# A change to a kernel

A Trainium2 kernel in raw Bass. Each change is traced through the code before it is run; then its result is given, and at the end why.

## The inputs

From the reference program:

~~~python
kernel_name = 'mk_metaformer_d1_conv_nhwc256_r4_10b186'
~~~

The reference program's inputs, by name, type and shape:

~~~text
x: float32 [32, 16, 16, 64]
L0_conv_w_q: float32 [1, 1, 64, 256]
L0_conv_w_k: float32 [1, 1, 64, 256]
L0_conv_w_v: float32 [1, 1, 64, 256]
L0_conv_w_local: float32 [3, 3, 256, 256]
L0_conv_b_local: float32 [256]
L0_conv_w_out: float32 [1, 1, 256, 64]
L0_conv_b_out: float32 [64]
L0_ffn_Wg: float32 [64, 8]
L0_ffn_bg: float32 [8]
L0_ffn_W1: float32 [8, 64, 256]
L0_ffn_b1: float32 [8, 256]
L0_ffn_W2: float32 [8, 256, 64]
L0_ffn_b2: float32 [8, 64]
~~~

## The kernel

This version passes the check below. Parts that the changes do not touch are left out, as marked.

~~~python
import itertools
import numpy as np
import concourse.bass as bass
from concourse import mybir
from contextlib import ExitStack
F32 = mybir.dt.float32
F16 = mybir.dt.float16
U32 = mybir.dt.uint32
ACT = mybir.ActivationFunctionType
ALU = mybir.AluOpType
AX = mybir.AxisListType
B, HI, WI, C = 32, 16, 16, 64
HEADS, DK, WSZ = 8, 32, 8
HC = HEADS * DK
E, HID = 8, 256
P = 128
WT = WSZ * WSZ
NT = B * HI * WI // P
TG = 4
NG = NT // TG
# ... lines 21 to 25 left out
PADH = HI + 2
KH = HID // P
# ... lines 28 to 36 stand in the diff
REC = R_B2 + C // 2
F = C - 1
SLOTS = 22
REACH = 6
LANES = 16
GANG = 4
# ... lines 43 to 58 left out
def wait(eng, sem, value):
    if value > 0:
        eng.wait_ge(sem, value)
# ... lines 62 to 66 left out
LOADS = (0, QT // 2, QT, 2 * QT, 3 * QT, NT)
LAST = NG + 3
BATCH = [(2 * b, 2) for b in range(NG // 2)]
# ... lines 70 to 77 left out
PLANS = {b: STEADY for b in range(3)}
# ... lines 79 to 87 left out
def parts(b, step, g, u):
    slots = PLANS[b].get(step, ())
    return [k for k, slot in enumerate(slots if isinstance(slots, tuple) else (slots,)) if stats_slot(b) + slot == 4 * g + u]
def due(step, g, u):
    return [(b, k) for b in range(NB) for k in parts(b, step, g, u)]
EARLY = 5
FIRST = TG * (BATCH[EARLY][0] + BATCH[EARLY][1]) - CLS
# ... lines 95 to 107 stand in the diff
def tiles_of(b):
    return range(TG * BATCH[b][0], TG * (BATCH[b][0] + BATCH[b][1]))
def program(nc, x, w_qk, w_vh, w_v, w_local, b_local, w_out, b_out, wg, wg_last, w1, w1_last, b2, w2, cst, cst16, rows_hbm, out):
    ctx = ExitStack()
    with ctx:
        def sb(name, shape, dt=F32):
            return ctx.enter_context(nc.sbuf_tensor(name, shape, dt))
        def sem(name):
            return ctx.enter_context(nc.semaphore(name))
# ... lines 117 to 120 left out
        cst_sb = sb("cst_sb", [P, 6, CLS])
        seq16 = sb("seq16", [P, 2, P], F16)
        ones32 = sb("ones32", [P, CLS])
# ... lines 124 to 139 left out
        wrec = sb("wrec", [P, E, REC])
        wg_sb = sb("wg_sb", [P, E])
        wg_hl = sb("wg_hl", [P, 2, E], F16)
        x_sb = sb("x_sb", [P, NT, C])
        rowb = sb("rowb", [P, NT, ROW])
# ... lines 145 to 155 left out
        bt = sb("bt", [P, 2, TG * 2, P])
# ... lines 157 to 159 left out
        pn = sb("pn", [P, 2, HEADS * WT])
# ... lines 161 to 181 left out
        th = sb("th", [P, BT])
        cid = sb("cid", [P, BT])
        oh = sb("oh", [P, BT + 1, CLS], F16)
        rk = sb("rk", [P, BT + 1, CLS])
        pr_ = sb("pr_", [P, BT, CLS])
        cnt = sb("cnt", [P, CLS])
        posu = sb("posu", [P, NT], U32)
# ... lines 189 to 202 stand in the diff
        w1l = wl[:, E * (HID + C):E * (2 * HID + C)].rearrange("p (e n) -> p e n", e=E)
        rec16 = wrec[:].bitcast(F16)
        row16 = rowb[:].bitcast(F16)
        x1 = rowb[:, :, C:2 * C]
        def records(flat, first, count):
            return [flat[:, first + k * 2 * REC:first + (k + 1) * 2 * REC].rearrange("p (x r) -> p x r", x=2) for k in range(count)]
        zf = zs[:].rearrange("p b t a c -> p (b t a c)")
        xq = bd[:, :, :, 0]
        xw = bt[:, :, :, 0:C]
        xr = zf[:, 0:SLOTS * ROW].rearrange("p (s r) -> p s r", s=SLOTS)
        xt0 = SLOTS * ROW
        xtt = zf[:, xt0:xt0 + 3 * C].bitcast(F16).rearrange("p (s n) -> p s n", s=3)
# ... lines 215 to 227 stand in the diff
        wout_in = sem("wout_in")
        wloc_in = sem("wloc_in")
# ... lines 230 to 257 left out
        w1_ready = sem("w1_ready")
# ... lines 259 to 269 left out
        dots_done = sem("dots_done")
# ... lines 271 to 281 left out
        att_done = sem("att_done")
        y_ready = sem("y_ready")
        yt_done = sem("yt_done")
        x1_ready = sem("x1_ready")
# ... lines 286 to 300 left out
        route_step = sem("route_step")
        gap_ready = sem("gap_ready")
        tanh_ready = sem("tanh_ready")
        weights_ready = sem("weights_ready")
        class_ready = sem("class_ready")
        rank_done = sem("rank_done")
        rank_ready = sem("rank_ready")
        pos_ready = sem("pos_ready")
# ... lines 309 to 319 stand in the diff
        row_in = [sem(f"row_in{i}") for i in range(SLOTS)]
        xt3_done = sem("xt3_done")
# ... lines 322 to 325 left out
        ffn2_done = sem("ffn2_done")
        comb_step = sem("comb_step")
        comb_ready = sem("comb_ready")
        stored = [sem(f"stored{i}") for i in range(LANES)]
# ... lines 330 to 345 left out
        outb = [banks[4], banks[7]]
        vlb = [banks[4], banks[3], banks[4]]
        vltb = [banks[3], banks[4], banks[3]]
        def half(bank):
# ... lines 350 to 356 stand in the diff
            _, values = nc.values_load_multi_w_load_instructions(
                words, engines=[eng.engine], min_val=0, max_val=most,
                skip_runtime_bounds_check_because="the table is written on the chip from counts that lie in this range")
            return values
        @block.sync
        def _(sp):
            def load_x(k):
                tiles = slice(LOADS[k], LOADS[k + 1])
                sp.dma_start(x_sb[:, tiles, :], x_tiles[:, tiles, :]).then_inc(x_in[k], 16)
            load_x(0)
            sp.dma_start(wvTh[:], w_vh).then_inc(wv_in, 16)
            sp.dma_start(wvT[:], w_v).then_inc(wv_in, 16)
            load_x(1)
            sp.dma_start(rows[0:2, :], b_local.rearrange("(k n) -> k n", n=P)).then_inc(rows_in, 16)
            for k in range(2):
                sp.dma_start(rows[2:3, k * C:(k + 1) * C], b_out.unsqueeze(0)).then_inc(rows_in, 16)
            for k in range(2):
                sp.dma_start(wloc[:, k], w_local.rearrange("a b i o -> i (a b) o")[k * P:(k + 1) * P]).then_inc(wloc_in, 16)
            for k in range(2, len(LOADS) - 1):
                load_x(k)
            sp.dma_start(wg_sb[:], wg).then_inc(ffn_in, 16)
            sp.dma_start(wgl_sb[:], wg_last).then_inc(ffn_in, 16)
            sp.dma_start(wrec[:, :, R_W2:R_B2], w2).then_inc(ffn_in, 16)
            sp.wait_ge(cv_ready, 2)
            sp.dma_start(cv[C:P], cv[0:C]).then_inc(cv_in, 16)
# ... lines 382 to 409 stand in the diff
            nc.gpsimd.memset(ones32[:], 1.0).then_inc(ident_ready, 1)
            pool.wait_ge(pool_step, 1)
            nc.gpsimd.affine_select(out=ident[:], in_=ident[:], compare_op=ALU.not_equal, fill=1.0, base=0,
                                    pattern=[[-1, P]], channel_multiplier=1).then_inc(ident_ready, 1)
            pool.wait_ge(ident_ready, 2)
            nc.gpsimd.tensor_copy(ident16[:], ident[:]).then_inc(ident_ready, 1)
            for w in range(2):
                pool.wait_ge(ident_ready, 3 + w)
                nc.gpsimd.tensor_copy(sel16[:, w].rearrange("p (k a c) -> p k a c", k=2, c=WSZ),
                                      ident16[:].rearrange("p (a n c) -> p a n c", n=2, c=WSZ)[:, :, w].unsqueeze(1)
                                      .broadcast_to([P, 2, WSZ, WSZ])).then_inc(ident_ready, 1)
            for k in range(2):
                rows_k = slice(k * C, (k + 1) * C)
                pool.wait_ge(ident_ready, 5 + k)
                nc.gpsimd.tensor_copy(both16[rows_k], ident16[rows_k, rows_k].unsqueeze(1).broadcast_to([C, 2, C])).then_inc(ident_ready, 1)
# ... lines 425 to 433 stand in the diff
                if u == 1:
# ... lines 435 to 443 left out
            def normalise(g, u):
# ... lines 445 to 452 left out
                if u == 3:
                    wait(pool, xn_ready, at(g, 1, 0))
                    wait(pool, half_ready, at(g, 2, 2))
                    nc.gpsimd.tensor_tensor(hl[:, b, :, 1, :], xn[:, b], hl[:, b, :, 0, :], ALU.subtract).then_inc(norm_ready, 1)
# ... lines 457 to 462 left out
            def token_norm(b, part):
                n = TG * BATCH[b][1]
                lo, hi = tiles_of(b)[0], tiles_of(b)[-1] + 1
                me, qe, mo, qo = (st[:, lo:hi, k] for k in (1, 2, 4, 5))
                m, a, v, r = (vp[:, k, 0:n] for k in range(4))
# ... lines 468 to 474 stand in the diff
                    linked()
                    link(nc.gpsimd.tensor_tensor(a, a, a, ALU.mult))
                    linked()
                    link(nc.gpsimd.tensor_scalar(a, a, C / 4.0, C * EPS_T, ALU.mult, ALU.add))
                if part == 1:
# ... lines 480 to 499 left out
            def low_half(g):
                tiles = slice(g * TG, (g + 1) * TG)
                wait(pool, high2_ready, g + 1)
                nc.gpsimd.tensor_tensor(row16[:, tiles, C:C + F], xn2[:, g % 2, :, 0:F], row16[:, tiles, 0:F],
                                        ALU.subtract).then_inc(norm2_ready, 1)
            def fold_last(u):
                if u == 0:
                    pool.wait_ge(w1_in, 16 * 3)
                experts = slice(2 * u, 2 * u + 2)
                nc.gpsimd.tensor_tensor(w1s[:, experts], w1s[:, experts], w1l[:, experts], ALU.subtract).then_inc(w1_folded, 1)
            def send(b, k):
                t = tiles_of(b)[k]
                if k == 0:
                    wait(pool, pos_ready, b + 1)
                    wait(pool, weights_ready, b + 1)
# ... lines 515 to 522 stand in the diff
                for u in range(TG):
# ... lines 524 to 534 left out
                    if real(t):
# ... lines 536 to 540 left out
                        nc.gpsimd.tensor_tensor(pn[:, v % 2, :].rearrange("p (h j) -> p h j", h=HEADS), pe_[:, v % 2],
                                                rs[:, v % 2].unsqueeze(2).broadcast_to([P, HEADS, WT]), ALU.mult).then_inc(pn_ready, 1)
                    if is_step(g, 2):
                        fold_last(u)
            for u in range(1, TG):
# ... lines 546 to 564 stand in the diff
            act.dma_start(wo_h[:], w_out[0, 0].rearrange("(h d) o -> d h o", d=DK)).then_inc(wout_in, 16)
            act.dma_start(wo_sb[:], w_out[0, 0].rearrange("(k i) o -> i k o", i=P)).then_inc(wout_in, 16)
            act.dma_start(cst_sb[:], cst).then_inc(cst_in, 16)
            act.dma_start(seq16[:], cst16).then_inc(cst_in, 16)
# ... lines 569 to 573 left out
            def token_halves(b, k):
                tiles = tiles_of(b)
# ... lines 576 to 719 left out
            def rows_t(j):
# ... lines 721 to 729 stand in the diff
                nc.scalar.activation(hh[:, j % 2], hidb[j % 2][:].rearrange("p (q n) -> p q n", q=4), ACT.Gelu,
# ... lines 731 to 736 stand in the diff
            def link(ins):
# ... lines 738 to 740 left out
            rn = [0]
            def rstep(ins):
                rn[0] += 1
                ins.then_inc(route_step, 1)
                return rn[0]
            def rlink(ins):
                dve.wait_ge(route_step, rstep(ins))
# ... lines 748 to 801 left out
            def classes(b, part):
# ... lines 803 to 813 left out
                if part == 1:
                    dve.wait_ge(route_step, rn[0])
# ... lines 816 to 818 left out
                    nc.vector.scalar_tensor_tensor(signed, tied, 2.0, fall, ALU.mult, ALU.subtract).then_inc(gap_ready, 1)
# ... lines 820 to 822 left out
                    if b > 0 and BATCH[b][1] < BATCH[b - 1][1]:
                        rlink(nc.vector.memset(oh[:, n], 0.0))
                    nc.vector.tensor_tensor(oh[:, 0:n], c2.unsqueeze(2).broadcast_to([P, n, CLS]),
                                            cst_sb[:, 0].unsqueeze(1).broadcast_to([P, n, CLS]), ALU.is_equal).then_inc(class_ready, 1)
            def weights(b):
# ... lines 828 to 835 stand in the diff
                wait(dve, rank_ready, b + 1)
                if b == 0:
                    rstep(nc.vector.tensor_copy(cnt[:], cst_sb[:, 1]))
                dve.wait_ge(route_step, rn[0])
                rlink(nc.vector.tensor_tensor(pr_[:, 0:n], rk[:, 0:n], cnt[:].unsqueeze(1).broadcast_to([P, n, CLS]), ALU.add))
                rstep(nc.vector.tensor_tensor(cnt[:], cnt[:], rk[:, n], ALU.add))
                rlink(nc.vector.tensor_tensor(pr_[:, 0:n], pr_[:, 0:n], oh[:, 0:n], ALU.mult))
                with nc.allow_low_precision(reason="one term of each sum is not zero, and it is a whole number below 2 ** 24"):
                    nc.vector.tensor_reduce(posu[:, tiles], pr_[:, 0:n], axis=AX.X, op=ALU.add).then_inc(pos_ready, 1)
            def token_norm(b, part):
                n = TG * BATCH[b][1]
                lo, hi = tiles_of(b)[0], tiles_of(b)[-1] + 1
# ... lines 848 to 858 left out
                if part == 1:
# ... lines 860 to 866 left out
                    nc.vector.tensor_tensor(nm[:, lo:hi], m, rstd[:, lo:hi], ALU.mult).then_inc(ln2_ready, 1)
# ... lines 868 to 874 left out
            def low_half(g):
                tiles = slice(g * TG, (g + 1) * TG)
                dve.wait_ge(route_step, rn[0])
                wait(dve, norm2_ready, g)
                wait(dve, high2_ready, g + 1)
# ... lines 880 to 934 stand in the diff
                bank, first, n = (banks[5], 0, FIRST) if part == 0 else (outb[1], 2 * P, REST)
                nc.vector.tensor_copy(tbu[:, part * FIRST:part * FIRST + n], bank[0:3, first:first + n]).then_inc(table_ready, 1)
                dve.wait_ge(table_ready, part + 1)
            experts = [None, None]
            def take_weights(d, x):
                if x == 0:
# ... lines 941 to 955 stand in the diff
                if is_step(g, -1):
# ... lines 957 to 959 left out
                if is_step(g, 3):
                    dve.wait_ge(ffn_in, 16 * 3)
                    link(nc.vector.tensor_tensor(wg_sb[:], wg_sb[:], wgl_sb[:], ALU.subtract))
                    link(nc.vector.tensor_scalar(wg_sb[:], wg_sb[:], WS, None, ALU.mult))
# ... lines 964 to 969 stand in the diff
                        src = dots[v % 2][:].rearrange("p (h j) -> p h j", h=HEADS)
                        wait(dve, dots_done, at(t, TG, v + 1))
                        nc.vector.tensor_reduce(mx[:, v % 2], src, axis=AX.X, op=ALU.max).then_inc(mx_ready, 1)
                        wait(dve, mx_ready, at(t, TG, v + 1))
                        wait(dve, exp_ready, at(t, TG, v - 1))
                        nc.vector.tensor_tensor(sc[:, v % 2], src, mx[:, v % 2].unsqueeze(2).broadcast_to([P, HEADS, WT]),
                                                ALU.subtract).then_inc(sub_ready, 1)
                    t, v = tile(g, u - 1)
                    if real(t):
                        wait(dve, exp_ready, at(t, TG, v + 1))
                        nc.vector.reduce_sum(sm[:, v % 2], pe_[:, v % 2], axis=AX.X).then_inc(sum_ready, 1)
# ... lines 981 to 1039 left out
                    for b in range(NB):
# ... lines 1041 to 1056 left out
                        for k in parts(b, "weights", g, u):
                            weights(b)
                            if b == SHARED:
                                dve.wait_ge(att_done, NG)
                                dve.wait_ge(w1_ready, TG + 1)
                            if b >= SHARED:
                                for d in range(2 * (b - SHARED), 2 * (b - SHARED) + 2):
                                    take_weights(d, 0)
                                    take_weights(d, 1)
# ... lines 1066 to 1072 stand in the diff
                        normalise(nn, x_sb, 0)
                        dve.wait_ge(g_halves, 2)
                        nc.vector.tensor_tensor(g_lo[:], g32, g_hi[:], ALU.subtract).then_inc(g_ready, 1)
                    if is_step(g, 0) and u == 0:
# ... lines 1077 to 1120 stand in the diff
            def early_hold(n):
# ... lines 1122 to 1190 left out
            def second_xt(b, g):
                wait(pe, norm2_ready, groups(b)[-1] + 1)
                if b < LATE:
                    if real(sh(g, -2)):
                        wait(pe, x1_ready, at(sh(g, -2), 2, 2))
                else:
# ... lines 1197 to 1203 stand in the diff
            def gate_logits(b, g, u):
                n = TG * BATCH[b][1]
                wait(pe, xs2_ready, b + 1)
                if b < LATE and real(sh(g, -2)):
                    wait(pe, x1_ready, at(sh(g, -2), 2, 2 if u == 3 else 0))
# ... lines 1209 to 1383 left out
            def rows_t(j):
                wait(pe, row_in[j % SLOTS], 16 * (j // SLOTS + 1))
                wait(pe, xt3_ready, j - 1)
                flat = xr[:, j % SLOTS, 0:C].bitcast(F16)
                for m in HALVES:
                    last = nc.tensor.transpose(half(xtb[j % 2])[m, 0:P], flat[:, m], ident16[:])
                last.then_inc(xt3_done, 1)
            def ffn1(j):
# ... lines 1392 to 1397 stand in the diff
                for q in range(4):
# ... lines 1399 to 1405 left out
            def ffn2(j):
                wait(pe, comb_ready, j - 1)
# ... lines 1408 to 1413 stand in the diff
                wait(pe, gelu_ready, j + 1)
# ... lines 1415 to 1420 left out
                if j == TABLE:
                    pe.wait_ge(tb_ready, 2)
                    last = nc.tensor.transpose(outb[1][0:3, 2 * P:2 * P + REST], tb[0:REST, 0:3], ident[0:REST, 0:REST])
                last.then_inc(ffn2_done, 1)
# ... lines 1425 to 1434 left out
def kernel(**inputs):
# ... lines 1436 to 1442 left out
    laid.update((name, np.ascontiguousarray(inputs[name])) for name in _INS)
# ... lines 1444 to 1446 left out
        return np.concatenate([both, both], axis=0)
# ... lines 1448 to 1451 left out
    laid['w1_last'] = beside(np.broadcast_to(w1[-1:], w1.shape), np.zeros_like(b1))
    b2 = np.zeros((P, E, C), np.float32)
    b2[0] = b2[32] = inputs['L0_ffn_b2']
    laid['b2'] = b2
    laid['w2'] = np.asarray(inputs['L0_ffn_W2']).reshape(E, KH, P, C).transpose(2, 0, 1, 3).reshape(P, E, KH * C)
# ... lines 1457 to 1465 stand in the diff
    arrays, args = {}, []
    for name, a in laid.items():
# ... lines 1468 to 1474 stand in the diff
    return r.results[0]["out"].reshape(B, HI, WI, C)
~~~

## The check

Each version is built for the chip and then run in the instruction-level simulator with its race detector on. The run must end, and the outputs must be finite and agree with the reference within bounds. A version can fail by a data race, a semaphore race, a deadlock, NaN or inf, wrong values, a read of memory that it has not written, or a refusal by the build. The simulator fills memory that was never written with NaN and refuses most reads of bytes that still belong to an earlier tile.

## Change 1, to the kernel above

~~~diff
--- before.py
+++ after.py
@@ -28,9 +28,9 @@
 BT = 2 * TG
 CLS = E * (E - 1) // 2
 CAP = NT * P
-DYN = NT - 1
-BLOCKS = CLS + DYN
-NOROW = NT * P
+SEG = P + CAP
+DYN = NT
+BLOCKS = CLS - 1 + DYN
 ROW = 2 * C + 4
 R_W2 = KH * P
 R_B2 = R_W2 + KH * C
@@ -95,13 +95,18 @@
 REST = DYN - FIRST
 HEAD = 7
 TABLE = FIRST + 5
+SEAMS = CLS - 1
+MERGED = FIRST + SEAMS
+IDX, W0, W1, IDXU = range(2 * C, 2 * C + 4)
 def full_of(j):
     if j < FIRST:
         return j
-    return j - CLS if j >= FIRST + CLS else None
+    return j - SEAMS if j >= MERGED else None
 HALVES = (slice(0, C), slice(C, P))
 def block_of(d):
-    return d if d < FIRST else d + CLS
+    return d if d < FIRST else d + SEAMS
+def out_of(j):
+    return full_of(j)
 PAIR_OF = list(itertools.combinations(range(E), 2))
 def groups(b):
     return range(BATCH[b][0], BATCH[b][0] + BATCH[b][1])
@@ -189,14 +194,15 @@
         tbl = sb("tbl", [P, 9, CLS])
         took = sb("took", [P, CLS])
         full = sb("full", [P, CLS])
-        past = sb("past", [P, CLS], U32)
-        oidx = sb("oidx", [P, CLS], U32)
+        seam = sb("seam", [P, CLS])
+        oidx = sb("oidx", [P, REST], U32)
         tblu = sb("tblu", [P, 2, CLS], U32)
         tcol = sb("tcol", [P, 4])
         tb = sb("tb", [P, 8])
         tbu = sb("tbu", [3, DYN], U32)
         zrow = sb("zrow", [P, ROW])
-        lastu = sb("lastu", [1, CLS], U32)
+        fillu = sb("fillu", [1, CLS], U32)
+        seamu = sb("seamu", [1, CLS], U32)
         wl = wloc[:].rearrange("p k t o -> p (k t o)")
         w1s = wl[:, 0:E * HID].rearrange("p (e n) -> p e n", e=E)
         b2s = wl[:, E * HID:E * (HID + C)].rearrange("p (e c) -> p e c", e=E)
@@ -215,13 +221,13 @@
         ob = bt[:].rearrange("p b t j -> p (b t j)")[:, 0:LANES * C].rearrange("p (s c) -> p s c", s=LANES)
         af = aa[:].rearrange("p b a t -> p (b a t)")
         hh = af[:, 0:2 * 4 * P].rearrange("p (s q n) -> p s q n", s=2, q=4)
-        wcur = (records(x_sb[:].rearrange("p t c -> p (t c)"), 0, 4) + records(wl, 0, 5) + records(af, 2 * 4 * P, 3)
+        wcur = (records(x_sb[:].rearrange("p t c -> p (t c)"), 0, 4) + records(wl, 0, 5)
                 + records(bd[:].rearrange("p b t k j -> p (b t k j)"), 0, 2)
                 + [records(t[:].rearrange("p b h j -> p (b h j)"), 0, 1)[0] for t in (sc, pe_, pt)]
-                + records(pn[:].rearrange("p b n -> p (b n)"), 0, 1)
-                + records(rowb[:].rearrange("p t r -> p (t r)"), 0, 10))
+                + records(pn[:].rearrange("p b n -> p (b n)"), 0, 1))
         RING = len(wcur)
-        SENT_FROM = RING - 10
+        acc = af[:, 2 * 4 * P:2 * 4 * P + (REST + 1) * (C + 1)].rearrange("p (b c) -> p b c", b=REST + 1)
+        seamed = bt[:].rearrange("p b t j -> p (b t j)")[:, LANES * C:LANES * C + 2 * (C + 1)].rearrange("p (s c) -> p s c", s=2)
         banks = [ctx.enter_context(nc.psum_tensor(f"bank{i}", [P, 512], F32)) for i in range(8)]
         wqk_in = sem("wqk_in")
         wv_in = sem("wv_in")
@@ -309,11 +315,18 @@
         sent = [sem("sent_early"), sem("sent_late")]
         rows_set = sem("rows_set")
         filled = sem("filled")
-        last_ready = sem("last_ready")
+        fill_at = sem("fill_at")
+        seam_at = sem("seam_at")
+        tails_zero = sem("tails_zero")
+        acc_zero = sem("acc_zero")
+        acc_done = sem("acc_done")
+        slots_ready = sem("slots_ready")
+        idxf_ready = sem("idxf_ready")
+        second_ready = sem("second_ready")
+        begun = sem("begun")
         tb_ready = sem("tb_ready")
         power_in = sem("power_in")
         power_out = sem("power_out")
-        masked = sem("masked")
         gate_out_ready = sem("gate_out_ready")
         tb_done = sem("tb_done")
         table_ready = sem("table_ready")
@@ -350,7 +363,7 @@
             return bank[:, 0:256].bitcast(F16)
         def weights_of(j):
             if full_of(j) is None:
-                lo, hi = PAIR_OF[j - FIRST]
+                lo, hi = PAIR_OF[j - FIRST + 1]
                 return wrec[:, lo:hi + 1:hi - lo]
             return wcur[full_of(j) % RING]
         def values_of(eng, words, most):
@@ -382,28 +395,41 @@
             sp.dma_start(w1s, w1).then_inc(w1_in, 16)
             sp.dma_start(w1l, w1_last).then_inc(w1_in, 16)
             sp.dma_start(b2s, b2).then_inc(w1_in, 16)
-            sp.wait_ge(rows_set, 4)
-            sp.dma_start(rows_hbm.rearrange("(k n) r -> n k r", n=CAP)[0:P], zrow[:].unsqueeze(1).broadcast_to([P, CLS + 1, ROW])).then_inc(filled, 16)
+            sp.wait_ge(rows_set, 3)
+            sp.dma_start(rows_hbm[0:CLS * SEG].rearrange("(k n) r -> n k r", n=SEG)[0:P], zrow[:].unsqueeze(1).broadcast_to([P, CLS, ROW])).then_inc(filled, 16)
+            def zero_tails(classes):
+                for c in classes:
+                    if c == 0:
+                        sp.wait_ge(fill_at, 1)
+                    if c % GANG == 0:
+                        tails[:] = values_of(sp, fillu[0:1, c:c + GANG], CLS * SEG)
+                    sp.dma_start(rows_hbm[bass.ds(tails[c % GANG], P), :], zrow[:]).then_inc(tails_zero, 16)
+            tails = [None] * GANG
             for j in range(BLOCKS):
                 d, k = full_of(j), j - FIRST
                 if j == 0:
                     sp.wait_ge(table_ready, 1)
                     sp.wait_ge(sent[0], 16 * (FIRST + CLS))
                 if k == 0:
-                    sp.wait_ge(last_ready, 1)
+                    sp.wait_ge(seam_at, 1)
+                    sp.wait_ge(tails_zero, 16 * CLS)
                     sp.wait_ge(sent[1], 16 * (NT - FIRST - CLS))
                 if d == FIRST:
                     sp.wait_ge(table_ready, 2)
                 if d is None and k % GANG == 0:
-                    starts = values_of(sp, lastu[0:1, k:k + GANG], CLS * CAP - P)
+                    starts = values_of(sp, seamu[0:1, k + 1:min(k + 1 + GANG, CLS)], CLS * SEG)
                 if d is not None and (d - FIRST * (d >= FIRST)) % GANG == 0:
-                    starts = values_of(sp, tbu[2:3, d:min(d + GANG, FIRST if d < FIRST else DYN)], CLS * CAP)
+                    starts = values_of(sp, tbu[0:1, d:min(d + GANG, FIRST if d < FIRST else DYN)], CLS * SEG)
                 wait(sp, xt3_done, j - REACH + 1)
                 if j >= SLOTS:
                     i = j - SLOTS
-                    sp.wait_ge(stored[i % LANES], 16 * (i // LANES + 1))
+                    sp.wait_ge(comb_ready, i + 1)
+                    if i < FIRST:
+                        sp.wait_ge(stored[i % LANES], 16 * (i // LANES + 1))
                 start = starts[(d if d is not None and d < FIRST else k if d is None else d - FIRST) % GANG]
                 sp.dma_start(xr[:, j % SLOTS], rows_hbm[bass.ds(start, P), :]).then_inc(row_in[j % SLOTS], 16)
+                if FIRST - 14 <= j < FIRST:
+                    zero_tails(range(2 * (j - FIRST + 14), 2 * (j - FIRST + 15)))
         @block.gpsimd
         def _(pool):
             nc.gpsimd.memset(ident[:], 0.0).then_inc(pool_step, 1)
@@ -425,9 +451,8 @@
             pool.wait_ge(ident_ready, 7)
             nc.gpsimd.memset(xsp[:], 0.0).then_inc(zeroed, 1)
             nc.gpsimd.memset(half_pow[:], -0.5).then_inc(rows_set, 1)
-            nc.gpsimd.memset(zrow[:, 0:2 * C + 2], 0.0).then_inc(rows_set, 1)
-            nc.gpsimd.iota(zrow[:, 2 * C + 2:ROW].bitcast(U32), [[0, 2]], base=NOROW, channel_multiplier=0).then_inc(rows_set, 1)
-            nc.gpsimd.iota(rowb[:, :, 2 * C + 2:ROW].bitcast(U32), [[P, NT], [0, 2]], base=0, channel_multiplier=1).then_inc(rows_set, 1)
+            nc.gpsimd.memset(zrow[:], 0.0).then_inc(rows_set, 1)
+            nc.gpsimd.iota(rowb[:, :, IDXU].bitcast(U32), [[P, NT], [0, 1]], base=0, channel_multiplier=1).then_inc(rows_set, 1)
             nc.gpsimd.memset(row16[:, :, F], XS).then_inc(rows_set, 1)
             nc.gpsimd.memset(row16[:, :, C + F], 0.0).then_inc(rows_set, 1)
             def before_normalise(g, u):
@@ -468,7 +493,7 @@
                 if part == 0:
                     wait(pool, stats2_ready, groups(b)[-1] + 1)
                     if b == 0:
-                        pool.wait_ge(rows_set, 6)
+                        pool.wait_ge(rows_set, 5)
                     link(nc.gpsimd.tensor_tensor(a, me, mo, ALU.subtract))
                     link(nc.gpsimd.tensor_tensor(v, qe, qo, ALU.add))
                     link(nc.gpsimd.tensor_tensor(m, me, mo, ALU.add))
@@ -515,8 +540,9 @@
                     wait(pool, norm2_ready, groups(b)[-1] + 1)
                     if b == 0:
                         pool.wait_ge(filled, 16)
+                        pool.wait_ge(idxf_ready, 1)
                 nc.gpsimd.indirect_dma_start(out=rows_hbm, out_offset=bass.IndirectOffsetOnAxis(ap=posu[:, t:t + 1], axis=0),
-                                             in_=rowb[:, t], in_offset=None, bounds_check=CLS * CAP - 1,
+                                             in_=rowb[:, t], in_offset=None, bounds_check=CLS * SEG - 1,
                                              oob_is_err=False).then_inc(sent[int(b > EARLY)], 16)
             def body(g):
                 nn = sh(g, 2)
@@ -546,19 +572,19 @@
                 before_normalise(1, u)
                 normalise(1, u)
             steps(body, 0, LAST)
-            for j in range(BLOCKS):
-                wait(pool, comb_ready, j + 1)
-                if full_of(j) is None:
-                    k = j - FIRST
-                    pool.wait_ge(masked, k + 1)
-                    idx_j = oidx[:, k:k + 1]
+            for o in range(DYN):
+                j = block_of(o)
+                if j < FIRST:
+                    pool.wait_ge(comb_ready, j + 1)
+                    idx_j = xr[:, j % SLOTS, IDXU:IDXU + 1].bitcast(U32)
                 else:
-                    idx_j = xr[:, j % SLOTS, 2 * C + 2:2 * C + 3].bitcast(U32)
+                    pool.wait_ge(comb_ready, j + 1)
+                    idx_j = oidx[:, o - FIRST:o - FIRST + 1]
                 nc.gpsimd.indirect_dma_start(out=out, out_offset=bass.IndirectOffsetOnAxis(ap=idx_j, axis=0),
-                                             in_=ob[:, j % LANES], in_offset=None, bounds_check=NT * P - 1,
-                                             oob_is_err=False).then_inc(stored[j % LANES], 16)
+                                             in_=ob[:, o % LANES], in_offset=None, bounds_check=NT * P - 1,
+                                             oob_is_err=False).then_inc(stored[o % LANES], 16)
             for k in range(LANES):
-                pool.wait_ge(stored[k], 16 * len(range(k, BLOCKS, LANES)))
+                pool.wait_ge(stored[k], 16 * len(range(k, DYN, LANES)))
         @block.scalar
         def _(act):
             act.dma_start(wqkT[:], w_qk).then_inc(wqk_in, 16)
@@ -721,9 +747,24 @@
                 wait(act, xt3_done, j + 1)
                 wait(act, hid_done, j - 2)
                 nc.scalar.copy(xtt[:, j % 3], half(xtb[j % 2])[:, 0:P]).then_inc(xt3_ready, 1)
+            act.wait_ge(dots_done, NT)
+            act.wait_ge(rows_set, 2)
+            nc.scalar.copy(acc, zrow[:, 0:C + 1].unsqueeze(1).broadcast_to([P, REST + 1, C + 1])).then_inc(acc_zero, 1)
             nc.scalar.activation(ybias[:], ybias[:], ACT.Gelu)
             rows_t(0)
             rows_t(1)
+            second = [None] * GANG
+            def take_second(d):
+                if d % GANG == 0 or d == HEAD:
+                    begin = d - d % GANG
+                    second[:] = values_of(act, tbu[2:3, begin:begin + GANG], E - 1)
+                if d == HEAD:
+                    act.wait_ge(x1_ready, 2 * NG)
+                    act.wait_ge(att_done, NG)
+                    act.wait_ge(w1_ready, TG + 1)
+                if d >= RING:
+                    act.wait_ge(ffn2_done, block_of(d - RING) + 1)
+                nc.scalar.copy(wcur[d % RING][:, 1:2], wrec[:, bass.ds(second[d % GANG], 1)]).then_inc(second_ready, 1)
             for j in range(BLOCKS):
                 wait(act, ffn2_done, j - 1)
                 wait(act, hid_done, j + 1)
@@ -731,6 +772,8 @@
                                      scale=1.0 / (XS * WS)).then_inc(gelu_ready, 1)
                 if j + 2 < BLOCKS:
                     rows_t(j + 2)
+                if j + HEAD < FIRST:
+                    take_second(j + HEAD)
         @block.vector
         def _(dve):
             n = [0]
@@ -828,8 +871,8 @@
                 n = TG * BATCH[b][1]
                 tiles = slice(tiles_of(b)[0], tiles_of(b)[-1] + 1)
                 wait(dve, tanh_ready, b + 1)
-                rstep(nc.vector.tensor_scalar(rowb[:, tiles, 2 * C], th[:, 0:n], 0.5, 0.5, ALU.mult, ALU.add))
-                nc.vector.tensor_scalar(rowb[:, tiles, 2 * C + 1], th[:, 0:n], -0.5, 0.5, ALU.mult, ALU.add).then_inc(weights_ready, 1)
+                rstep(nc.vector.tensor_scalar(rowb[:, tiles, W0], th[:, 0:n], 0.5, 0.5, ALU.mult, ALU.add))
+                nc.vector.tensor_scalar(rowb[:, tiles, W1], th[:, 0:n], -0.5, 0.5, ALU.mult, ALU.add).then_inc(weights_ready, 1)
             def positions(b):
                 n = TG * BATCH[b][1]
                 tiles = slice(tiles_of(b)[0], tiles_of(b)[-1] + 1)
@@ -880,55 +923,56 @@
                 nc.vector.tensor_tensor(row16[:, tiles, C:C + F], xn2[:, g % 2, :, 0:F], row16[:, tiles, 0:F],
                                         ALU.subtract).then_inc(norm2_ready, 1)
             base, k0 = cst_sb[:, 1], cst_sb[:, 5]
-            jcol = cst_sb[:, 4, 0:1]
+            jcol, jcol128 = cst_sb[:, 4, 0:1], cst_sb[:, 4, 1:2]
             def last_blocks():
                 dve.wait_ge(route_step, rn[0])
-                nc.vector.scalar_tensor_tensor(lastu[:], cnt[0:1], float(-P), base[0:1], ALU.add, ALU.max).then_inc(last_ready, 1)
-            def full_blocks(part):
-                count_full(part)
-                scan_full(full[:])
-                pick_class()
-                place_blocks()
-                split_full(part)
-            def count_full(part):
-                rstep(nc.vector.tensor_copy(tbl[:, 0:2], cst_sb[:, 2:4]))
+                nc.vector.tensor_copy(fillu[:], cnt[0:1]).then_inc(fill_at, 1)
+            def full_blocks():
                 rlink(nc.vector.tensor_tensor(tbl[:, 3], cnt[:], base, ALU.subtract))
                 rlink(nc.vector.tensor_scalar(tblu[:, 0], tbl[:, 3], float(P - 1), float(P), ALU.add, ALU.max))
                 rlink(nc.vector.tensor_scalar(tblu[:, 1], tblu[:, 0], 7, None, ALU.logical_shift_right))
                 rlink(nc.vector.tensor_scalar(full[:], tblu[:, 1], 1.0, None, ALU.subtract))
-                if part == 0:
-                    rstep(nc.vector.memset(tbl[:, 2], 0.0))
-                else:
-                    rstep(nc.vector.tensor_copy(tbl[:, 2], took[:]))
-                    rlink(nc.vector.tensor_tensor(tbl[:, 8], full[:], took[:], ALU.subtract))
-            def scan_full(f):
-                rlink(nc.vector.tensor_tensor_scan(tbl[:, 4], ones32[:], f, 0.0, ALU.mult, ALU.add))
+                rlink(nc.vector.tensor_tensor_scan(tbl[:, 4], ones32[:], full[:], 0.0, ALU.mult, ALU.add))
                 rlink(nc.vector.tensor_scalar(tbl[:, 5], tbl[:, 4], jcol, None, ALU.is_le))
                 rstep(nc.vector.reduce_sum(tcol[:, 0:1], tbl[:, 5], axis=AX.X))
-                rlink(nc.vector.tensor_tensor(tbl[:, 6], tbl[:, 5], f, ALU.mult))
+                rlink(nc.vector.tensor_tensor(tbl[:, 6], tbl[:, 5], full[:], ALU.mult))
                 rstep(nc.vector.reduce_sum(tcol[:, 1:2], tbl[:, 6], axis=AX.X))
-            def pick_class():
+                pick_class(cst_sb[:, 1:4])
+                rlink(nc.vector.tensor_tensor(tcol[:, 2:3], jcol, tcol[:, 1:2], ALU.subtract))
+                rlink(nc.vector.scalar_tensor_tensor(tb[:, 0:1], tcol[:, 2:3], float(P), tb[:, 0:1], ALU.mult, ALU.add))
+                nc.vector.memset(tb[:, 3:4], 0.0).then_inc(tb_ready, 1)
+                rlink(nc.vector.tensor_tensor(took[:], full[:], tbl[:, 4], ALU.subtract))
+                rlink(nc.vector.tensor_scalar(took[:], took[:], float(FIRST), 0.0, ALU.add, ALU.max))
+                rlink(nc.vector.tensor_tensor(took[:], took[:], full[:], ALU.min))
+            def pick_class(source):
                 rlink(nc.vector.tensor_scalar(tbl[:, 7], k0, tcol[:, 0:1], None, ALU.is_equal))
-                rlink(nc.vector.tensor_tensor(tbl[:, 5:8], tbl[:, 0:3], tbl[:, 7:8].broadcast_to([P, 3, CLS]), ALU.mult))
-                rstep(nc.vector.reduce_sum(tb[:, 0:3], tbl[:, 5:8], axis=AX.X))
-            def place_blocks():
-                rlink(nc.vector.tensor_tensor(tcol[:, 2:3], jcol, tcol[:, 1:2], ALU.subtract))
-                rstep(nc.vector.tensor_tensor(tcol[:, 2:3], tcol[:, 2:3], tb[:, 2:3], ALU.add))
-                rlink(nc.vector.tensor_scalar(tcol[:, 3:4], tcol[:, 0:1], float(CLS), float(P), ALU.is_lt, ALU.mult))
-                rlink(nc.vector.tensor_tensor(tcol[:, 3:4], tcol[:, 3:4], tcol[:, 2:3], ALU.mult))
-                rlink(nc.vector.scalar_tensor_tensor(tb[:, 2:3], tcol[:, 0:1], float(CAP), tcol[:, 3:4], ALU.mult, ALU.add))
-                nc.vector.memset(tb[:, 3:4], 0.0).then_inc(tb_ready, 1)
-            def split_full(part):
+                rlink(nc.vector.tensor_tensor(tbl[:, 5:8], source, tbl[:, 7:8].broadcast_to([P, 3, CLS]), ALU.mult))
+                rlink(nc.vector.reduce_sum(tb[:, 0:3], tbl[:, 5:8], axis=AX.X))
+            def second_table(part):
                 if part == 0:
-                    rlink(nc.vector.tensor_tensor(took[:], full[:], tbl[:, 4], ALU.subtract))
-                    rlink(nc.vector.tensor_scalar(took[:], took[:], float(FIRST), 0.0, ALU.add, ALU.max))
-                    rlink(nc.vector.tensor_tensor(took[:], took[:], full[:], ALU.min))
-                else:
-                    rstep(nc.vector.tensor_scalar(tbl[:, 4], full[:], float(P), float(P), ALU.mult, ALU.add))
-                    rlink(nc.vector.tensor_scalar(tbl[:, 5], full[:], 0.0, None, ALU.is_gt))
-                    rlink(nc.vector.tensor_tensor(tbl[:, 4], tbl[:, 4], tbl[:, 3], ALU.subtract))
-                    rlink(nc.vector.tensor_tensor(tbl[:, 4], tbl[:, 4], tbl[:, 5], ALU.mult))
-                    rlink(nc.vector.tensor_scalar(past[:], tbl[:, 4], jcol, float(NOROW), ALU.is_gt, ALU.mult))
+                    rstep(nc.vector.tensor_copy(tbl[:, 1:3], cst_sb[:, 2:4]))
+                    rlink(nc.vector.scalar_tensor_tensor(tbl[:, 0], took[:], float(P), base, ALU.mult, ALU.add))
+                    rlink(nc.vector.tensor_tensor(tbl[:, 8], cnt[:], tbl[:, 0], ALU.subtract))
+                if part == 1:
+                    rlink(nc.vector.tensor_tensor_scan(tbl[:, 4], ones32[:], tbl[:, 8], 0.0, ALU.mult, ALU.add))
+                    rlink(nc.vector.tensor_tensor(tblu[:, 0], tbl[:, 4], tbl[:, 8], ALU.subtract))
+                    rlink(nc.vector.tensor_scalar(tblu[:, 1], tblu[:, 0], P - 1, None, ALU.bitwise_and))
+                    rlink(nc.vector.tensor_scalar(tbl[:, 3], tblu[:, 1], 0.0, None, ALU.subtract))
+                if part == 2:
+                    nc.vector.tensor_tensor(seamu[:], tbl[0:1, 0], tbl[0:1, 3], ALU.subtract).then_inc(seam_at, 1)
+                    rlink(nc.vector.tensor_scalar(tbl[:, 5], tbl[:, 3], jcol, None, ALU.is_le))
+                    rstep(nc.vector.scalar_tensor_tensor(seam[:], tbl[:, 3], 0.0, tbl[:, 5], ALU.is_gt, ALU.mult))
+                    nc.vector.tensor_scalar(tblu[:, 1], tblu[:, 0], 7, None, ALU.logical_shift_right).then_inc(slots_ready, 1)
+                if part == 3:
+                    rlink(nc.vector.tensor_tensor(tbl[:, 5], tbl[:, 8], tbl[:, 4], ALU.subtract))
+                    rstep(nc.vector.tensor_tensor(tbl[:, 0], tbl[:, 0], tbl[:, 5], ALU.add))
+                    rlink(nc.vector.tensor_scalar(tbl[:, 6], tbl[:, 4], jcol128, None, ALU.is_le))
+                    rlink(nc.vector.reduce_sum(tcol[:, 0:1], tbl[:, 6], axis=AX.X))
+                if part == 4:
+                    pick_class(tbl[:, 0:3])
+                if part == 5:
+                    rlink(nc.vector.tensor_tensor(tb[:, 0:1], tb[:, 0:1], jcol128, ALU.add))
+                    nc.vector.memset(tb[:, 3:4], 0.0).then_inc(tb_ready, 1)
             def read_table(part):
                 if part == 0:
                     dve.wait_ge(tb_done, 1)
@@ -941,15 +985,13 @@
                     since = d - FIRST if d >= FIRST else d
                     if since % GANG == 0:
                         end = min(d + GANG, FIRST if d < FIRST else DYN)
-                        experts[0], experts[1] = (values_of(dve, tbu[k:k + 1, d:end], E - 1) for k in range(2))
+                        experts[0], experts[1] = (values_of(dve, tbu[k:k + 1, d:end], E - 1) if k == 1 or not HEAD < d < FIRST else None
+                                                   for k in (1, 2))
                     if d >= RING:
                         dve.wait_ge(ffn2_done, block_of(d - RING) + 1)
-                    if d == SENT_FROM:
-                        dve.wait_ge(sent[0], 16 * (FIRST + CLS))
-                        dve.wait_ge(sent[1], 16 * (NT - FIRST - CLS))
                 since = d - FIRST if d >= FIRST else d
                 ins = nc.vector.tensor_copy(wcur[d % RING][:, x:x + 1], wrec[:, bass.ds(experts[x][since % GANG], 1)])
-                if x == 1:
+                if x == 1 or HEAD <= d < FIRST:
                     ins.then_inc(wcur_ready, 1)
             def body(g):
                 nxt, prv2, nn = sh(g, 1), sh(g, -2), sh(g, 2)
@@ -964,6 +1006,8 @@
                     link(nc.vector.tensor_copy(wg_hl[:, 0], wg_sb[:]))
                     nc.vector.tensor_tensor(wg_hl[:, 1], wg_sb[:], wg_hl[:, 0], ALU.subtract).then_inc(gatew_ready, 1)
                     nc.vector.memset(oh[:, BT], 0.0).then_inc(gatew_ready, 1)
+                    dve.wait_ge(rows_set, 3)
+                    nc.vector.tensor_scalar(rowb[:, :, IDX], rowb[:, :, IDXU].bitcast(U32), 0.0, None, ALU.subtract).then_inc(idxf_ready, 1)
                 for u in range(TG):
                     t, v = tile(g, u)
                     if real(t):
@@ -1066,7 +1110,7 @@
                         for k in parts(b, "place", g, u):
                             positions(b)
                         if b == SHARED + 1 and parts(b, "norm", g, u) == [0]:
-                            full_blocks(0)
+                            full_blocks()
                         if b == SHARED and parts(b, "logits", g, u):
                             read_table(0)
                     if u == 3 and nn == 0:
@@ -1077,44 +1121,82 @@
                         rsqrt(2, QT // 2, QT)
             steps(body, -2, LAST)
             last_blocks()
-            def combine(j):
+            def first_sum(j):
                 row = xr[:, j % SLOTS]
-                wait(dve, ffn2_done, j + 1)
-                wait(dve, stored[j % LANES], 16 * (j // LANES))
-                nc.vector.scalar_tensor_tensor(ob[:, j % LANES], outb[j % 2][:, 0:C], row[:, 2 * C:2 * C + 1], row[:, C:2 * C],
-                                               ALU.mult, ALU.add).then_inc(comb_step, 1)
+                dve.wait_ge(ffn2_done, j + 1)
+                if j < FIRST:
+                    wait(dve, stored[j % LANES], 16 * (j // LANES))
+                    nc.vector.scalar_tensor_tensor(ob[:, j % LANES], outb[j % 2][:, 0:C], row[:, W0:W0 + 1], row[:, C:2 * C],
+                                                   ALU.mult, ALU.add).then_inc(comb_step, 1)
+                elif j < MERGED:
+                    wait(dve, acc_done, j - FIRST - 1)
+                    nc.vector.scalar_tensor_tensor(seamed[:, j % 2], outb[j % 2][:, C:2 * C + 1], row[:, W1:W1 + 1], row[:, C:2 * C + 1],
+                                                   ALU.mult, ALU.add).then_inc(comb_step, 1)
+                else:
+                    o = out_of(j)
+                    dve.wait_ge(begun, o - FIRST + 1)
+                    nc.vector.scalar_tensor_tensor(ob[:, o % LANES], outb[j % 2][:, 0:C], row[:, W0:W0 + 1], ob[:, o % LANES],
+                                                   ALU.mult, ALU.add).then_inc(comb_step, 1)
+            def second_sum(j):
+                row = xr[:, j % SLOTS]
                 dve.wait_ge(comb_step, j + 1)
-                nc.vector.scalar_tensor_tensor(ob[:, j % LANES], outb[j % 2][:, C:2 * C], row[:, 2 * C + 1:2 * C + 2], ob[:, j % LANES],
-                                               ALU.mult, ALU.add).then_inc(comb_ready, 1)
-            def mask(k):
-                j = FIRST + k
+                if FIRST <= j < MERGED:
+                    nc.vector.scalar_tensor_tensor(seamed[:, j % 2, 0:C], outb[j % 2][:, 0:C], row[:, W0:W0 + 1], seamed[:, j % 2, 0:C],
+                                                   ALU.mult, ALU.add).then_inc(comb_ready, 1)
+                else:
+                    o = out_of(j)
+                    nc.vector.scalar_tensor_tensor(ob[:, o % LANES], outb[j % 2][:, C:2 * C], row[:, W1:W1 + 1], ob[:, o % LANES],
+                                                   ALU.mult, ALU.add).then_inc(comb_ready, 1)
+            slots = [None] * GANG
+            def seam_sum(j):
+                k = j - FIRST
+                if k == 0:
+                    dve.wait_ge(acc_zero, 1)
+                    dve.wait_ge(slots_ready, 1)
+                    dve.wait_ge(route_step, rn[0])
+                if k % GANG == 0:
+                    slots[:GANG] = values_of(dve, tblu[0:1, 1, k + 1:min(k + 1 + GANG, CLS)], REST)
+                at_ = acc[:, bass.ds(slots[k % GANG], 1)].rearrange("p b c -> p (b c)")
+                dve.wait_ge(comb_ready, j + 1)
+                wait(dve, acc_done, k)
+                nc.vector.scalar_tensor_tensor(at_, seamed[:, j % 2], seam[:, k + 1:k + 2], at_, ALU.mult, ALU.add).then_inc(acc_done, 1)
+            def begin(j):
+                o = out_of(j)
+                row, b = xr[:, j % SLOTS], o - FIRST
                 dve.wait_ge(row_in[j % SLOTS], 16 * (j // SLOTS + 1))
-                nc.vector.scalar_tensor_tensor(oidx[:, k:k + 1], xr[:, j % SLOTS, 2 * C + 2:2 * C + 3].bitcast(U32), 2 * NOROW - 1,
-                                               past[:, k:k + 1], ALU.bitwise_and, ALU.bitwise_or).then_inc(masked, 1)
+                wait(dve, stored[o % LANES], 16 * (o // LANES))
+                if b == 0:
+                    dve.wait_ge(acc_done, SEAMS)
+                nc.vector.tensor_tensor(oidx[:, b:b + 1], row[:, IDX:IDX + 1], acc[:, b, C:C + 1], ALU.add)
+                nc.vector.tensor_tensor(ob[:, o % LANES], row[:, C:2 * C], acc[:, b, 0:C], ALU.add).then_inc(begun, 1)
             taken = 8
             while taken < 2 * HEAD:
                 take_weights(taken // 2, taken % 2)
                 taken += 1
+            taken = HEAD
             for j in range(BLOCKS):
-                combine(j)
-                if j == FIRST - 8:
-                    count_full(1)
-                if j == FIRST - 4:
-                    split_full(1)
-                    dve.wait_ge(route_step, rn[0])
-                if j == TABLE - 4:
-                    scan_full(tbl[:, 8])
-                if j == TABLE - 3:
-                    pick_class()
-                if j == TABLE - 2:
-                    place_blocks()
+                if j == MERGED:
+                    seam_sum(j - 1)
+                    begin(j)
+                first_sum(j)
+                if FIRST < j < MERGED:
+                    seam_sum(j - 1)
+                if MERGED <= j < BLOCKS - 1:
+                    begin(j + 1)
+                second_sum(j)
+                if j in (0, 2, 4):
+                    second_table(j // 2)
+                if j in (TABLE - 6, TABLE - 4, TABLE - 3):
+                    second_table({6: 3, 4: 4, 3: 5}[TABLE - j])
                 if j == TABLE:
                     read_table(1)
-                if full_of(j) is None:
-                    mask(j - FIRST)
-                ahead = min(2 * (j + 1 + HEAD), 2 * FIRST) if j < TABLE else 2 * FIRST + (j - TABLE + 1) * 7 // 4
-                while taken < 2 * DYN and taken < ahead:
-                    take_weights(taken // 2, taken % 2)
+                ahead = min(j + 1 + HEAD, FIRST) if j <= TABLE else FIRST + min(RING, (j - TABLE + 1) * 3 // 4)
+                if j >= MERGED:
+                    ahead = FIRST + RING + (j - MERGED + 1) * 7 // 10
+                while taken < min(ahead, DYN):
+                    take_weights(taken, 0)
+                    if taken >= FIRST:
+                        take_weights(taken, 1)
                     taken += 1
         @block.tensor
         def _(pe):
@@ -1197,7 +1279,7 @@
                     wait(pe, xw_ready, NG)
                     wait(pe, gate_out_ready, b)
                 if b == 0:
-                    pe.wait_ge(rows_set, 6)
+                    pe.wait_ge(rows_set, 5)
                 for v, t in enumerate(tiles_of(b)):
                     last = nc.tensor.transpose(rt_bank(b)[:].bitcast(F16)[:, v * P:(v + 1) * P], row16[:, t, 0:2 * C], ident16[:])
                 last.then_inc(xt2_done, 1)
@@ -1392,6 +1474,8 @@
                 wait(pe, xt3_ready, j + 1)
                 if full_of(j) is not None:
                     pe.wait_ge(wcur_ready, full_of(j) + 1)
+                    if full_of(j) >= HEAD:
+                        pe.wait_ge(second_ready, min(full_of(j), FIRST - 1) - HEAD + 1)
                 if j == 0:
                     pe.wait_ge(table_ready, 1)
                 wait(pe, gelu_ready, j - 1)
@@ -1408,6 +1492,8 @@
                 if j == TABLE + 2:
                     pe.wait_ge(table_ready, 2)
                 o = outb[j % 2][:, 0:2 * C]
+                if j in (FIRST, FIRST + 1):
+                    nc.tensor.matmul(outb[j % 2][:, 2 * C:2 * C + 1], seq16[:, 1], seq16[:, 0, 0:1], start=True, stop=True)
                 for m in HALVES:
                     nc.tensor.matmul(o[m], seq16[:, 1, m], weights_of(j)[:, :, R_B2:REC].bitcast(F16), start=True, stop=False,
                                      skip_group_check=True)
@@ -1457,9 +1543,10 @@
     lo, hi = np.triu_indices(E, 1)
     cst = np.zeros((P, 6, CLS), np.float32)
     cst[:, 0] = lo * E + hi
-    cst[:, 1] = np.arange(CLS) * CAP
+    cst[:, 1] = np.arange(CLS) * SEG + P
     cst[:, 2], cst[:, 3] = lo, hi
     cst[:, 4] = np.arange(P)[:, None]
+    cst[:, 4, 1] *= P
     cst[:, 5] = np.arange(CLS)
     laid['cst'] = cst
     laid['cst16'] = np.stack([np.triu(np.ones((P, P)), 1), np.ones((P, P))], axis=1).astype(np.float16)
@@ -1468,7 +1555,7 @@
         a = np.ascontiguousarray(a)
         arrays[f"in_{name}"] = a
         args.append(nc.dram_tensor(f"in_{name}", a.shape, mybir.dt.from_np(a.dtype), kind="ExternalInput").ap())
-    args.append(nc.dram_tensor("rows_hbm", ((CLS + 1) * CAP, ROW), F32, kind="Internal").ap())
+    args.append(nc.dram_tensor("rows_hbm", (CLS * SEG + P, ROW), F32, kind="Internal").ap())
     args.append(nc.dram_tensor("out", (B * HI * WI, C), F32, kind="ExternalOutput").ap())
     program(nc, *args)
     r = run_bass_kernel_spmd(nc, [arrays], core_ids=[0])
~~~

### Trace

1. Hunks in order.
 - Constants: `SEG` = 128+8192 = 8320, `DYN` = 64, `BLOCKS` = 27+64 = 91, `FIRST` = 4·12−28 = 20, `REST` = 44, `SEAMS` = 27, `MERGED` = 47, `TABLE` = 25. Row columns: `IDX` 128, `W0` 129, `W1` 130, `IDXU` 131.
 - Buffers: `seam`, `oidx`, `fillu`, `seamu`; `wcur` shrinks; `acc` lies in `af`, `seamed` in `bt`.
 - Semaphores added: `fill_at`, `seam_at`, `tails_zero`, `acc_zero`, `acc_done`, `slots_ready`, `idxf_ready`, `second_ready`, `begun`.
 - SP: prefix fill, `zero_tails`, new table rows, new `xr` slot release.
 - Pool: `rows_set` now ends at 5; one store per output block.
 - ACT: `acc` zeroing and `take_second`.
 - DVE: index column, tables, `seam_sum`, `begin`, weight schedule.
 - PE: waits and a one-column matmul. Host: bases and `jcol128`.

2. Coverage of the rows. 48 tiles are ranked early, so the full blocks number at least 48−28 = 20 = `FIRST`. The rest is 8192−20·128 = 44·128 rows, exactly `REST` blocks. `second_table` forms start `took*P+base`, remainder `cnt`−start, exclusive sum, and m = sum mod 128. A main block b takes the class with cumulative sum above 128b, at start − exclusive + 128b. Rows past that class must be zero. A seam block for class k reads from start−m and keeps partitions p ≥ m if m > 0. Classes 1..27 match `PAIR_OF[j - FIRST + 1]`. If m = 0 the main block already holds the class and `seam` is 0. Each partition is counted once.

3. Can a read reach unwritten HBM? Below a class lie P prefix rows, zeroed by the fill, and m ≤ 127. Above it lie P rows zeroed at `fillu` = final `cnt`. A class holding all 8192 rows ends at (c+1)·SEG; for c = 27 that is 232960, and the tensor has P rows more. An empty class has `full` 0 and starts on its own tail. Closed.

4. Tail order. `if FIRST - 14 <= j < FIRST` gives j = 6..19 and classes 0..27, two each: 28 DMAs. At j = 20 SP waits `tails_zero` 16·28 and `sent[1]` 16·16. Tails may overlap late scatters in time, but those write positions below final `cnt`, and tails start there. Early full blocks also lie below. `fill_at` comes after the DVE body; does SP stalling at j = 6 stop that body? The printed body has no wait on rows, so this closes.

5. Early table. `pick_class(cst_sb[:, 1:4])` gives base, lo, hi in `tb[:,0:3]`, then column 0 gains 128·(j − earlier blocks). `tbu` row 0 is the start, rows 1 and 2 experts. SP reads `tbu[0:1]`, DVE k in (1, 2), ACT `tbu[2:3]`. ACT has no direct wait on `table_ready`, but its first load follows `hid_done` 1, and `ffn1(0)` waits `table_ready` 1.

6. Late table. Parts 0, 1, 2 run at j = 0, 2, 4; parts 3, 4, 5 at j = 19, 21, 22. `tb` is complete before PE waits `tb_ready` 2 at j = 25. `seamu` is formed before part 3 changes `tbl[:, 0]`. `tblu[:, 1]` is not rewritten after `slots_ready`. Partition 43 compares with 5504, below the total 5632, so its class is valid. A trailing empty class can have slot 44, hence `REST + 1` slots of `acc`.

7. Space in aliases. `REC` = 416, so the old end in `af` was 1024+3·832 = 3520 words; the new one is 1024+45·65 = 3949. The declaration of `aa` is left out, so this cannot be closed from print. `seamed` ends at 1024+130 = 1154 of 2048 words of `bt`. The zeroing waits `dots_done` NT and `rows_set` 2, the second Pool increment, on `zrow`. The readers of `aa` are not printed either.

8. Index column. The iota increments `rows_set` to 3, DVE waits 3 and writes `IDX`, and Pool waits `idxf_ready` before the first send. In a seam, `outb[..., C:2*C+1]` times W1 plus `row[:, C:2*C+1]` puts `IDX` in column 64, provided PSUM column 128 is 0. Who writes it? The matmul at j = 20 and 21, with `seq16[:, 0, 0:1]`: column 0 of a strict upper triangle, all zeros. Do the later `start=True` matmuls lose it? The Trainium skill's PSUM page says that only bits are cleared and unwritten bytes keep their data. The table transpose uses columns 256..299. Column 128 survives to j = 46.

9. Does the PE write race a DVE read? `wait(pe, comb_ready, j - 1)` opens `ffn2(j)`, so block j−2 in that bank is finished. The DVE read of the table at j = 25 is held off from the next bank-7 write by `table_ready` 2 at j = 27.

10. Seam sums. `first_sum(22)` waits `acc_done` 1, the reader of `seamed[0]` from j = 20. `seam_sum(j-1)` waits `comb_ready` j and `acc_done` k, so equal slots accumulate in order. The last is `seam_sum(46)` at j = 47, giving 27, which `begin(47)` waits for. The Vector page warns that same-engine read after write needs a semaphore; `begun`, `comb_step` and `comb_ready` supply it.

11. Output lanes. `begin` for o = 20 waits `stored[4]` 16, from o = 4. Pool stores o after `comb_ready` j+1, which is later than the `oidx` write. Each lane ends at 4 DMAs = 64. SP frees a slot with `comb_ready`, plus `stored` for i < 20, where the DMA reads its index in `xr`.

12. Weights. ACT takes second halves for d = 7..19, 13 increments; PE waits min(d,19)−6, at most 13. DVE increments once per d. At d = 8 the second table load is skipped, at d = 20 both are loaded. d = 7 uses `experts[0]` from d = 4. Slot reuse: d = 35 waits `ffn2_done` 48 at DVE j = 48, already met there. ACT at d = 7 waits `x1_ready` 32, `att_done` and `w1_ready`, covering the aliased buffers seen.

13. Does the schedule starve PE? After j = 87 DVE has 35+41·7//10 = 63, so d ≤ 62; after j = 88 it has 64. Block 90 needs d = 63. With `ffn1(j+1)` ahead of `ffn2(j)` this arrives in time; with a lead of two it would hang. The calling loop is left out. The double buffers and `wait(pe, gelu_ready, j - 1)` permit a lead of one, so no fault is shown.

14. Legality: the position values stay below 2^24, bitwise operations are on U32, and the one-column matmul is fp16 into fp32 PSUM. No build refusal is apparent.

15. No fault follows from the printed lines. The riskiest new access is the tail and prefix reading of `rows_hbm`, closed by `sp.wait_ge(tails_zero, 16 * CLS)`. What remains is the size and readers of `aa` and the PE lead near block 90. The forecast is a pass.

Verdict before the run: it passes the check (chance of passing: 77 in 100).

### Result

The version passed the check. It also gave the right result on a Trainium2 chip.

## Why change 1 passed

A near version failed with a data race:

~~~text
RaceCondition: Single-core race (core 0)
WRITE(bt) without proper synchronization with prior op READ(bt) which is DVE instruction #915, but this WRITE is only synchronized with DVE instructions through #914.
Prior Instruction I-6006 : DVE TensorScalarPtr out=[dt.float32@aa_set:R[DVE_tmp_6004][[4096, 128], [1, 65]]] in=[dt.float32@bt_set+1024:[[2048, 128], [1, 65]], dt.float32@seam_set+3:[[28, 128], [1, 1]], dt.float32@aa_set:R[DVE_tmp_6004][[4096, 128], [1, 65]]] op0=AluOpType.mult reverse0=False op1=AluOpType.add reverse1=False apply_transpose=False is_tensor_scalar_addr=False is_scalar_tensor_tensor=True is_tensor_tensor_scan=False negate_second_output=False  update:S[acc_done]++1
[cut]
~~~

From that version to this one:

~~~diff
--- before.py
+++ after.py
@@ -1130,4 +1130,5 @@
                                                    ALU.mult, ALU.add).then_inc(comb_step, 1)
                 elif j < MERGED:
+                    wait(dve, acc_done, j - FIRST - 1)
                     nc.vector.scalar_tensor_tensor(seamed[:, j % 2], outb[j % 2][:, C:2 * C + 1], row[:, W1:W1 + 1], row[:, C:2 * C + 1],
                                                    ALU.mult, ALU.add).then_inc(comb_step, 1)
~~~

`seamed` has two halves and is refilled at every seam block: `first_sum(j)` writes `seamed[:, j % 2]`, which `seam_sum(j - 2)` last read. That read increments `acc_done` to j−21, exactly the value in `wait(dve, acc_done, j - FIRST - 1)`. The message shows the pair without that line: a read of `bt_set+1024` with `seam_set+3` is `seam_sum(22)`, and the next writer of that half is most likely `first_sum(24)`. It needs `acc_done` 3; the near version was synchronized only through #914, and the read is #915. `seam_sum(23)`, whose wait would also demand 3, is issued after that write.

The overwrites at j = 22 and 23 were probably covered by accident: `second_table(4)` at j = 21 and `second_table(5)` at j = 22 put `rlink` waits on later DVE increments between read and write. After j = 22 no part of `second_table` runs, so nothing like it stands between `seam_sum(22)` at j = 23 and `first_sum(24)`.

The rule comes from the message: program order on DVE does not order a write after an earlier read; a wait or an explicit drain must. The Vector skill page measures stale same-engine read-after-write, not this write-after-read, so harm on the chip from the missing wait is not run. `comb_step`, `comb_ready` and `begun` order the read-after-write pairs on `seamed` and `ob`; `acc_done` orders those on `acc`.

The trace in hindsight. The forecast was right. Step 10 decided it: it quotes `acc_done` 1 for `first_sum(22)` and names the earlier reader of that half, the very ordering the near version lacked. Step 7 left the size of `aa` open; the message prints 4096 words per partition, above the 3949 needed, and 2048 for `bt`, above 1154. Step 13 rested on a PE calling loop left out; the completed run settles that block 90 gets its weights. Step 7's unprinted readers of `aa` and step 14's build legality also rested on unseen or unrun matter; the run settles both. Step 15 named `rows_hbm` as riskiest, while the near failure lay in `seamed`.

To carry over. When a change adds a two-slot scratch buffer on one engine, find the last reader of each slot and check that the next overwrite waits for that reader's own increment or that of a later compute instruction on that engine, or follows an explicit drain, including trips where no unrelated wait stands between them.
